# A change to a kernel

A Trainium2 kernel in raw Bass. Each change is traced through the code before it is run; then its result is given, and at the end why.

## The inputs

From the reference program:

~~~python
kernel_name = 'mk_adaln_attn_ffn_d1_seqx_r4_61bf44'
~~~

The reference program's inputs, by name, type and shape:

~~~text
x: float32 [32, 64, 256]
itok_B_0_7: int32 [32]
itok_B_0_8: int32 [32]
L0_cond_weight: float32 [8, 256, 256]
L0_cond_bias: float32 [8, 256]
L0_attn_Wq: float32 [256, 256]
L0_attn_bq: float32 [256]
L0_attn_Wk: float32 [256, 256]
L0_attn_bk: float32 [256]
L0_attn_Wv: float32 [256, 256]
L0_attn_bv: float32 [256]
L0_attn_Wo: float32 [256, 256]
L0_attn_bo: float32 [256]
L0_attn_alpha: float32 [16, 5]
L0_attn_phi: float32 [16, 5]
L0_attn_temperature: float32 [1]
L0_attn_gamma: float32 [256]
L0_attn_beta: float32 [256]
L0_cond2_W1: float32 [10, 256, 64]
L0_cond2_b1: float32 [10, 64]
L0_cond2_W2: float32 [10, 64, 256]
L0_cond2_b2: float32 [10, 256]
L0_cond2_gamma: float32 [10, 256]
L0_cond2_beta: float32 [10, 256]
L0_ffn_wf: float32 [256, 256]
L0_ffn_uf: float32 [256, 256]
L0_ffn_bf: float32 [256]
L0_ffn_wi: float32 [256, 256]
L0_ffn_ui: float32 [256, 256]
L0_ffn_bi: float32 [256]
L0_ffn_wc: float32 [256, 256]
L0_ffn_uc: float32 [256, 256]
L0_ffn_bc: float32 [256]
L0_ffn_wo: float32 [256, 256]
L0_ffn_uo: float32 [256, 256]
L0_ffn_bo: float32 [256]
L0_ffn_in_c: float32 [256]
~~~

## The kernel

This version passes the check below. Parts that the changes do not touch are left out, as marked.

~~~python
import math
from contextlib import ExitStack
import concourse.bass as bass
from concourse import mybir
P = 128
F32 = mybir.dt.float32
I32 = mybir.dt.int32
ALU = mybir.AluOpType
ACT = mybir.ActivationFunctionType
B, L, D = 32, 64, 256
KC = D // P
H, HD = 16, 16
SIZES = (4, 8, 8, 8, 4)
NG = len(SIZES)
FIRST = [sum(SIZES[:g]) for g in range(NG + 1)]
GROUP = [g for g in range(NG) for _ in range(SIZES[g])]
GB = max(SIZES)
NT = GB * L
HC = H // KC
NP = H // 2
PC = NP // KC
QB = GB // 2
PB = 4
NQ = B // PB
NR = PB * L
SLOTS = 3
HV = HD + 1
TB = 2
A = 64
NF = 5
FREQS = (31.0, 37.0, 41.0, 43.0, 47.0)
NSUB, NLANG = 8, 10
EPS_LN, EPS_W = 1e-5, 1e-10
GATES = 3
WC_COLS = KC * D + KC
WA_COLS = KC * A + 2 * KC
W2_COLS = D + 1
TURN_BITS = 20
TURN = float(1 << TURN_BITS)
PI_LOW = 3.1415925
ROUND = 1.5 * 2.0 ** 23
TWO_PI_HI = 6.28125
TWO_PI_LO = 2 * math.pi - TWO_PI_HI
C_BQ, C_BK = 0, 2
C_TEMP = 4
C_ALPHA = 5
C_PHI = C_ALPHA + NP * NF
C_COLS = C_PHI + NP * NF
GCOLS = GATES * P
ON_ACT = [2, 2, 3, 3, 3, 4, 3, 4, 3, 4, 3, 4, 3, 4, 3, 4, 3, 4, 3, 4, 3, 4, 3, 4, 3, 4, 3, 4, 3, 3, 3, 2]
ACT_BEFORE = [sum(ON_ACT[:n]) for n in range(B + 1)]
SCORE_AT = [NP * L * (GB - SIZES[0])] + [0] * (NG - 1)
UCOLS = NP * L
SCORES_FIRST = [True] + [False] * (NG - 1)
BIAS_BY_DVE = ()
BY_PE = (0, 1, 2, 6, 7)
BY_DVE = (3, 4, 5)
TAIL = (0, 3, 1, 4, 2, 5, 6, 7)
def pairs_of(n):
    per = NP // SIZES[GROUP[n]]
    k = n - FIRST[GROUP[n]]
    return range(k * per, (k + 1) * per)
def unit_at(n):
    g = GROUP[n]
    return SCORE_AT[g] + (n - FIRST[g]) * UCOLS
def score_tiles(g, c):
    return FIRST[g] + c * SIZES[g] // 2
def tiles_for(n):
    g = GROUP[n]
    c, k = divmod(pairs_of(n)[-1], PC)
    return score_tiles(g, c) + SIZES[g] // 2 - 1 + k // 2
def last_unit_in(lo, hi, g):
    return max((m + 1 for m in range(FIRST[g]) if unit_at(m) < hi and unit_at(m) + UCOLS > lo), default=0)
def wait(eng, sem, value):
    if value > 0:
        eng.wait_ge(sem, value)
def build(nc, x_in, xt_in, ids_in, small_in, cond_in, down_in, up_in, up_b_in, rows_in, bo_in, wq_in, wk_in, wv_in, bv_in, wo_in,
          gate_w_in, gate_u_in, gate_b_in, c0_in, c0t_in, wout_in, uout_in, eye_in, out):
    with ExitStack() as ctx:
        def sb(name, shape, dt=F32):
            return ctx.enter_context(nc.sbuf_tensor(name, shape, dt))
        def pb(name, shape, dt=F32):
            return ctx.enter_context(nc.psum_tensor(name, shape, dt))
        def sem(name):
            return ctx.enter_context(nc.semaphore(name))
# ... lines 86 to 98 left out
        gate_w = sb("gate_w", [P, KC, 2, GCOLS])
        gate_u = sb("gate_u", [P, KC, 2, GCOLS])
        gate_b = sb("gate_b", [P, GCOLS])
        wout = sb("wout", [P, KC, D])
        uout = sb("uout", [P, KC, D])
# ... lines 104 to 112 left out
        qT = sb("qT", [P, KC, NT])
        kT = sb("kT", [P, KC, NT])
        qm = sb("qm", [P, GB, 2, 2, L])
# ... lines 116 to 137 left out
        cst = sb("cst", [P, P])
        cT = sb("cT", [P, KC, L])
# ... lines 140 to 148 left out
        small_s, ids_s, eye_s, qk_s, attention_s, rest_s = sem("small_in"), sem("ids_in"), sem("eye_in"), sem("qk_in"), sem("attention_in"), sem("rest_in")
        setup_pool, setup_dve, setup_link = sem("setup_pool"), sem("setup_dve"), sem("setup_link")
        scaled, centred = sem("scaled"), sem("centred")
# ... lines 152 to 154 left out
        q_done, q_ready, qm_loaded = sem("q_done"), sem("q_ready"), sem("qm_loaded")
        k_done, k_ready, v_done, v_ready = sem("k_done"), sem("k_ready"), sem("v_done"), sem("v_ready")
        s_done, s_copied = sem("s_done"), sem("s_copied")
# ... lines 158 to 165 left out
        row_centred, bias_added, mask_part, mask_ready, qm_dve, qm_act = sem("row_centred"), sem("bias_added"), sem("mask_part"), sem("mask_ready"), sem("qm_dve"), sem("qm_act")
# ... lines 167 to 175 left out
        rest_consts = ((rows, rows_in), (wout, wout_in), (gate_w, gate_w_in), (gate_u, gate_u_in), (gate_b, gate_b_in), (cst, c0_in),
                       (cT, c0t_in), (uout, uout_in))
        block = ctx.enter_context(nc.Block())
        def scal(col):
            return small[:, col:col + 1]
        def halves(j):
            return ((u * L, 2 * j + u) for u in range(2))
        def unit(n):
            return sc[:, unit_at(n):unit_at(n) + UCOLS]
        def pair_in(n, p):
            w = SIZES[GROUP[n]] * L
            lo = (p - pairs_of(n)[0]) * w
            return slice(lo, lo + w)
        def part(q):
            return slice(2 * q, 2 * q + 2)
        def chunks(q):
            return pr[:, q % 2, :].rearrange("p (c n) -> p c n", c=KC)
        def tiles(q):
            return pr[:, q % 2, :].rearrange("p (u d) -> p u d", d=D)
        banks = {0: pf[:, 0, :], 1: pf[:, 1, :], 2: pav[:, :], 6: pr[:, 0, :], 7: pr[:, 1, :]}
        def flat(ap):
            return ap.rearrange("p u d -> p (u d)")
        @block.sync
        def _(sp):
            def load_x(g):
                wait(sp, y_ready, g)
                n = SIZES[g] * L
                sp.dma_start(xg[:, :, 0:n], x_in[:, :, FIRST[g] * L:FIRST[g] * L + n]).then_inc(x_loaded, 16)
            def load_cond(g, j):
                wait(sp, y_ready, g)
                for b in (2 * j, 2 * j + 1):
                    s = sp.value_load(ids[0:1, FIRST[g] + b:FIRST[g] + b + 1], min_val=0, max_val=NSUB - 1)
                    sp.dma_start(wc[:, b, :], cond_in[bass.ds(s, 1)].rearrange("a p n -> p (a n)")).then_inc(wc_loaded[j], 16)
            def load_rest(q):
                s2 = q % 2
                wait(sp, z_ready, q - 1)
                sp.dma_start(xt[:, s2], xt_in[part(q)].rearrange("u p d -> p u d")).then_inc(xt_loaded[s2], 16)
                for b in range(PB):
                    half = slice(b % 2 * L, b % 2 * L + L)
                    s = sp.value_load(ids[0:1, B + q * PB + b:B + q * PB + b + 1], min_val=0, max_val=NLANG - 1)
                    sp.dma_start(wa[:, s2, b, :], down_in[bass.ds(s, 1)].rearrange("a p n -> p (a n)")).then_inc(rest_loaded[s2], 16)
                    sp.dma_start(w2[half, s2, b // 2, :], up_in[bass.ds(s, 1)].rearrange("a p n -> p (a n)")).then_inc(rest_loaded[s2], 16)
                    sp.dma_start(b2[half, s2, b // 2, :], up_b_in[bass.ds(s, 1)].rearrange("a p n -> p (a n)")).then_inc(rest_loaded[s2], 16)
            def spread_q(g, c):
                sp.wait_ge(q_ready, g * KC + c + 1)
                wait(sp, s_done, score_tiles(g, c) // 2)
                for h in range(HC):
                    r = slice(HD * h, HD * h + HD)
                    sp.dma_start(qm[r, 0:SIZES[g], h % 2, h % 4 // 2, :],
                                 qT[r, c, 0:SIZES[g] * L].rearrange("p (b n) -> p b n", n=L)).then_inc(qm_loaded, 16)
            def load_attention_consts():
                for dst, src in attention_consts:
                    sp.dma_start(dst[:], src).then_inc(attention_s, 16)
            def load_rest_consts():
                for dst, src in rest_consts:
                    sp.dma_start(dst[:], src).then_inc(rest_s, 16)
            def store(k):
                q = TAIL[k]
                sp.wait_ge(tail_out, k + 1)
                sp.dma_start(out[part(q)].rearrange("u p d -> p u d"), go[:, part(q)]).then_inc(stored, 16)
# ... lines 236 to 239 left out
            sp.wait_ge(ids_s, 16)
            load_cond(0, 0)
            sp.dma_start(wq[:], wq_in).then_inc(qk_s, 16)
            sp.dma_start(wk[:], wk_in).then_inc(qk_s, 16)
            load_attention_consts()
            load_rest_consts()
            spread_q(0, 1)
            load_x(1)
            load_cond(1, 0)
            load_cond(1, 1)
            load_cond(1, 2)
            load_cond(1, 3)
            load_rest(0)
# ... lines 253 to 290 left out
        def _(pool):
            def rooted(dst, src, sem):
                pool.tensor_scalar(dst, src, EPS_LN, None, ALU.add).then_inc(pool_link, 1)
                links[0] += 1
                pool.wait_ge(pool_link, links[0])
                pool.tensor_tensor(dst, dst, mhalf[:, :], ALU.pow).then_inc(sem, 1)
            def deviation_out(q):
                pool.wait_ge(sq_ready, q + 1)
                rooted(rs[:, q % 2, :], var[:, q % 2, :], std_ready)
            def deviation_adapted(q):
                pool.wait_ge(stat_ready, q + 1)
                rooted(rs2[:, q % 2, :], mv[:, q % 2, :, 1:2].rearrange("p j o -> p (j o)"), dev_ready)
            links = [0]
            pool.memset(qm[:], 0.0).then_inc(setup_pool, 1)
            pool.memset(ones[:, :], 1.0).then_inc(setup_pool, 1)
            pool.memset(vz[:], 0.0).then_inc(setup_pool, 1)
            pool.wait_ge(setup_pool, 3)
            for u in range(2):
                pool.memset(vz[u * L:(u + 1) * L, :, :, u, HD:HV].rearrange("p b k o -> p (b k) o"), 1.0).then_inc(setup_pool, 1)
            pool.wait_ge(setup_pool, 5)
            pool.memset(mhalf[:, :], -0.5).then_inc(setup_pool, 1)
            pool.wait_ge(setup_pool, 6)
            deviation_out(0)
            deviation_adapted(0)
            deviation_out(1)
            deviation_adapted(1)
            deviation_out(2)
            deviation_adapted(2)
            deviation_out(3)
            deviation_adapted(3)
            deviation_out(4)
# ... lines 322 to 329 left out
        def _(pe):
            def project(dst, w, src, oc, n, sem):
                for kc in range(KC):
                    mm = pe.matmul(dst[:, 0:n], w[:, kc, oc * P:(oc + 1) * P], src[:, kc, 0:n],
                                   start=(kc == 0), stop=(kc == KC - 1))
                mm.then_inc(sem, 1)
            def turn(dst, src, nj, sem):
                for c in range(KC):
                    for j in range(nj):
                        mm = pe.transpose(dst[:, c, j * P:(j + 1) * P], src[:, j, c * P:(c + 1) * P], eye[:, :])
                mm.then_inc(sem, 1)
            def condition(q, h):
                g = GROUP[q * PB]
                j = 2 * q - FIRST[g] // 2 + h
                if j == 0:
                    pe.wait_ge(x_loaded, g * 16 + 16)
                    wait(pe, s_copied, FIRST[g])
                pe.wait_ge(wc_loaded[j], 32 * sum(SIZES[k] > 2 * j for k in range(g + 1)))
                for kc in range(KC):
                    for row, b in halves(j):
                        mm = pe.matmul(pft[row:row + L, j, :], xg[:, kc, b * L:(b + 1) * L], wc[:, b, kc * D:(kc + 1) * D],
                                       start=(kc == 0), stop=(kc == KC - 1))
                mm.then_inc(cond_done, 1)
            def turn_tokens(g):
                pe.wait_ge(tok_ready, FIRST[g + 1] // PB)
                turn(pf, ytok, SIZES[g] // 2, ty_done)
            def queries(g, c):
                pe.wait_ge(y_ready, g + 1)
                if g == 0:
                    pe.wait_ge(qk_s, 32)
                wait(pe, q_ready, g * KC + c)
                if c == 1 and SCORES_FIRST[g]:
                    pe.wait_ge(s_copied, FIRST[g] + SIZES[g] // 2)
                project(pf[:, 0, :], wq, yT, c, SIZES[g] * L, q_done)
            def keys(g, c):
                pe.wait_ge(y_ready, g + 1)
                wait(pe, k_ready, g * KC + c)
                project(pf[:, 1, :], wk, yT, c, SIZES[g] * L, k_done)
            def values(q, h):
                g = GROUP[q * PB]
                if q == 0 and h == 0:
                    pe.wait_ge(attention_s, 16 * len(attention_consts))
                    pe.wait_ge(setup_pool, 5)
                pe.wait_ge(s_copied, FIRST[g] + SIZES[g] // 2)
                pe.wait_ge(k_ready, g * KC + KC)
                pvw = pf[:].rearrange("p c (b n) -> p (c b) n", n=P)
                for b in range(q * PB - FIRST[g] + 2 * h, q * PB - FIRST[g] + 2 * h + 2):
                    for kc in range(KC):
                        for u in range(2):
                            mm = pe.matmul(pvw[u * L:(u + 1) * L, b, :], yT[:, kc, b * L:(b + 1) * L], wv[:, kc, u, :],
                                           start=(kc == 0), stop=(kc == KC - 1))
                mm.then_inc(v_done, 1)
            def scores(m):
                g = GROUP[2 * m]
                c, h = divmod(m - FIRST[g] // 2, SIZES[g] // 4)
                if 2 * m == FIRST[g]:
                    pe.wait_ge(k_ready, g * KC + (1 if SCORES_FIRST[g] else KC))
                if c == 1 and h == 0:
                    pe.wait_ge(v_ready, g + 1)
                if h == 0:
                    if m == 0:
                        pe.wait_ge(qm_dve, 1)
                        pe.wait_ge(qm_act, 1)
                    wait(pe, qm_loaded, (g * KC + c) * 16 * HC)
                wait(pe, s_copied, 2 * m)
                for k in range(PB):
                    b = h * PB + k
                    for u in range(2):
                        for r in range(2):
                            mm = pe.matmul(pf[u * L:(u + 1) * L, r, k * P:(k + 1) * P], kT[r * L:(r + 1) * L, c, b * L:(b + 1) * L],
                                           qm[r * L:(r + 1) * L, b, u, :, :], start=True, stop=True)
                mm.then_inc(s_done, 1)
            def weighted(n):
                g = GROUP[n]
                nb, fill = SIZES[g], 2 * NP // SIZES[g]
                pe.wait_ge(w_ready, n + 1)
                if n == FIRST[g]:
                    pe.wait_ge(v_ready, g + 1)
                if n % 2 == 0:
                    wait(pe, att_ready, n // 2)
                for p in pairs_of(n):
                    at = unit(n)[:, pair_in(n, p)]
                    for b in range(nb):
                        r = slice(b % 2 * L, b % 2 * L + L)
                        col = (b // 2 * fill + p % fill) * 2 * HV
                        mm = pe.matmul(pav[r, col:col + 2 * HV], at[:, b * L:(b + 1) * L], vz[:, b, p, :, :].rearrange("p u d -> p (u d)"),
                                       start=True, stop=True)
                mm.then_inc(pv_done, 1)
            def turned(q):
                g = GROUP[q * PB]
                pe.wait_ge(att_ready, FIRST[g + 1] // 2)
                wait(pe, go_kept, q - 1)
                j = 2 * q - FIRST[g] // 2
                turn(chunks(q), atq[:, j:j + 2], 2, at_done)
            def output_projection(q, j):
                pe.wait_ge(at_ready, q + 1)
                if q == 0:
                    pe.wait_ge(centred, 1)
                own = q in BIAS_BY_DVE
                if j == 0 and not own:
                    pe.matmul(pr[:, q % 2, :], ones[:, :], bo[:, :], start=True, stop=True)
                for kc in range(KC):
                    mm = pe.matmul(tiles(q)[:, j, :], stage[:, q % 2, kc, j * P:(j + 1) * P], wo[:, kc, :],
                                   start=(own and j == 0 and kc == 0), stop=(kc == KC - 1), skip_group_check=True)
                mm.then_inc(o_done, 1)
            def turn_residual(q):
                pe.wait_ge(x1_ready, q + 1)
                turn(chunks(q), x1[:, part(q)], 2, rt_done)
            def adapter_down(q):
                pe.wait_ge(rt_ready, q + 1)
                pe.wait_ge(rest_loaded[q % 2], (q // 2 + 1) * 48 * PB)
                for j in range(2):
                    for kc in range(KC):
                        for row, b in halves(j):
                            mm = pe.matmul(pr[row:row + L, q % 2, j * L:(j + 1) * L], wa[:, q % 2, b, kc * A:(kc + 1) * A],
                                           stage[:, q % 2, kc, b * L:(b + 1) * L], start=(kc == 0), stop=(kc == KC - 1))
                mm.then_inc(down_done, 1)
            def adapter_up(q):
                pe.wait_ge(h_ready, q + 1)
                for j in range(2):
                    for row, b in halves(j):
                        mm = pe.matmul(tiles(q)[row:row + L, j, :], hT[row:row + A, q % 2, j, :], w2[row:row + A, q % 2, j, 0:D],
                                       start=True, stop=True)
                mm.then_inc(up_done, 1)
            def turn_normed(q):
                pe.wait_ge(n_ready, q + 1)
                norm = stage[:, q % 2].rearrange("p c (u d) -> p (c u) d", d=D)
                turn(chunks(q), norm, 2, nt_done)
            def input_gates(n, kc):
                q, t = n // PB, n % PB
                if t == 0:
                    pe.wait_ge(z_ready, q + 1)
                if n == 0:
                    pe.wait_ge(scaled, 2)
                pe.wait_ge(bias_set, n + 1)
                for u in range(2):
                    pe.matmul(pg[n % 2][u * L:(u + 1) * L, 0:GCOLS], zT[:, q % 2, kc, t * L:(t + 1) * L], gate_w[:, kc, u, :],
                              start=False, stop=(kc == KC - 1), skip_group_check=True)
            def state_gates(n):
                wait(pe, ct_ready, n)
                for kc in range(KC):
                    for u in range(2):
                        mm = pe.matmul(pg[n % 2][u * L:(u + 1) * L, 0:GCOLS], cT[:, kc, :], gate_u[:, kc, u, :],
                                       start=False, stop=(kc == KC - 1), skip_group_check=True)
                mm.then_inc(gate_done, 1)
            def state_turned(n):
                pe.wait_ge(c_ready, n + 1)
                pe.transpose(pct[:, :], cst[:, :], eye[:, :]).then_inc(ct_done, 1)
            def output_part(q, j):
                pe.wait_ge(z_ready, q + 1)
                for kc in range(KC):
                    mm = pe.matmul(tiles(q)[:, j, :], zT[:, q % 2, kc, j * P:(j + 1) * P], wout[:, kc, :],
                                   start=(kc == 0 and j == 0), stop=(kc == KC - 1), skip_group_check=True)
                if j == 1:
                    mm.then_inc(go_done, 1)
            def output_kept(q, j):
                pe.wait_ge(go_kept, q + 1)
                pe.wait_ge(s_copied, B)
                if q == 2:
                    pe.wait_ge(att_ready, B // 2)
                pe.matmul(banks[q][:, j * D:(j + 1) * D], eye[:, :], go[:, 2 * q + j, :], start=(j == 0), stop=True, skip_group_check=True)
            def state_output():
                pe.wait_ge(ct_ready, B)
                for row in (0, L):
                    for kc in range(KC):
                        mm = pe.matmul(pg[0][row:row + L, 0:D], cT[:, kc, :], uout[:, kc, :], start=(kc == 0), stop=(kc == KC - 1))
                mm.then_inc(hoc_done, 1)
            def output_sum(q):
                pe.wait_ge(hoc_ready, 1)
                pe.matmul(banks[q], eye[:, :], hoc[:, :].rearrange("p (o d) -> p o d", o=1).to_broadcast([P, 2, D]),
                          start=False, stop=True, skip_group_check=True).then_inc(tail_pe, 1)
# ... lines 501 to 506 left out
            turn_tokens(0)
            queries(0, 0)
            keys(0, 0)
            scores(0)
            queries(0, 1)
            keys(0, 1)
            values(0, 0)
            values(0, 1)
            weighted(0)
            weighted(1)
            scores(1)
            weighted(2)
            weighted(3)
            condition(1, 0)
            condition(1, 1)
            condition(2, 0)
            condition(2, 1)
            turn_tokens(1)
# ... lines 525 to 822 left out
        def _(act):
            def tokens(q):
                g = GROUP[q * PB]
                h = 2 * q - FIRST[g] // 2
                act.wait_ge(cond_done, FIRST[g + 1] // 2)
                act.activation(ytok[:, h:h + 2, :], pft[:, h:h + 2, :], ACT.Copy).then_inc(tok_ready, 1)
            def queries(g, c):
                n = SIZES[g] * L
                if c == 0:
                    wait(act, qm_loaded, (g * KC - 1) * 16 * HC)
                act.wait_ge(q_done, g * KC + c + 1)
                act.activation(qT[:, c, 0:n], pf[:, 0, 0:n], ACT.Identity, scale=qs[:, 0:1], bias=bqs[:, c:c + 1]).then_inc(q_ready, 1)
            def keys(g, c):
                n = SIZES[g] * L
                act.wait_ge(k_done, g * KC + c + 1)
                if g > 0:
                    act.wait_ge(s_done, score_tiles(g - 1, c + 1) // 2)
                act.activation(kT[:, c, 0:n], pf[:, 1, 0:n], ACT.Identity, bias=scal(C_BK + c)).then_inc(k_ready, 1)
            def mask_queries():
                act.wait_ge(q_ready, 1)
                act.wait_ge(setup_pool, 1)
                act.wait_ge(mask_ready, 1)
                nb = SIZES[0]
                for u in range(2):
                    op = act.activation(qm[:, 0:nb, u, 1, :], qT[:, 0, 0:nb * L].rearrange("p (b n) -> p b n", n=L),
                                        ACT.Identity, scale=mask[:, 1, u:u + 1])
                op.then_inc(qm_act, 1)
            def copy_scores(n):
                g, r = GROUP[n], n % 2
                nb = SIZES[g]
                c, h = divmod(n // 2 - FIRST[g] // 2, nb // 4)
                lo = SCORE_AT[g] + (c * PC + 2 * r) * nb * L
                wait(act, pv_done, last_unit_in(lo, lo + 2 * nb * L, g))
                act.wait_ge(s_done, n // 2 + 1)
                act.activation(sc[:, lo:lo + 2 * nb * L].rearrange("p (k b n) -> p b k n", k=2, n=L)[:, h * PB:(h + 1) * PB],
                               pf[:, r, :].rearrange("p (b k n) -> p b k n", b=PB, k=2), ACT.Copy).then_inc(s_copied, 1)
            def angle(n, f):
                if f == NF - ON_ACT[n]:
                    act.wait_ge(s_copied, tiles_for(n))
                    wait(act, score_ready, n - (SLOTS - 1))
                for p in pairs_of(n):
                    r = pair_in(n, p)
                    op = act.activation(ang[:, n % SLOTS, f, r], unit(n)[:, r], ACT.Identity,
                                        scale=TURN / FREQS[f], bias=phase[:, p * NF + f:p * NF + f + 1])
                op.then_inc(angle_act, 1)
            def sines(n, load):
                if load:
                    act.preload_act_table_set("silu_and_others")
                act.wait_ge(angle_ready, n + 1)
                a = ang[:, n % SLOTS, :, :].rearrange("p f n -> p (f n)")
                act.activation(a.bitcast(F32), a, ACT.Sin, scale=2 * PI_LOW / TURN, bias=qs[:, 3:4]).then_inc(sine_ready, 1)
            def weights(n, load):
                if load:
                    act.preload_act_table_set("sigmoid_and_others")
                act.wait_ge(score_ready, n + 1)
                act.activation(unit(n), unit(n), ACT.Sigmoid).then_inc(w_ready, 1)
            def turned(q):
                act.wait_ge(at_done, q + 1)
                act.activation(stage[:, q % 2], chunks(q), ACT.Copy).then_inc(at_ready, 1)
            def squares(q):
                act.wait_ge(o_done, 2 * q + 2)
                if q in BIAS_BY_DVE:
                    act.wait_ge(bias_added, BIAS_BY_DVE.index(q) + 1)
                for j in range(2):
                    op = act.activation(x1[:, 2 * q + j, :], tiles(q)[:, j, :], ACT.Square, scale=1.0 / math.sqrt(D),
                                        accum_out=var[:, q % 2, j:j + 1])
                op.then_inc(sq_ready, 1)
            def residual_turned(q):
                act.wait_ge(rt_done, q + 1)
                act.activation(stage[:, q % 2], chunks(q), ACT.Copy).then_inc(rt_ready, 1)
            def keep_output_part(q):
                act.wait_ge(go_done, q + 1)
                act.activation(flat(go[:, part(q)]), pr[:, q % 2, :], ACT.Copy).then_inc(go_kept, 1)
            def gate_bias(n):
                act.activation(pg[n % 2][:, 0:GCOLS], gate_b[:, :], ACT.Copy).then_inc(bias_set, 1)
            def gates(n):
                act.wait_ge(gate_done, n + 1)
                act.activation(gat[:, :], pg[n % 2][:, 0:GCOLS], ACT.Tanh).then_inc(gate_ready, 1)
                if n + 2 < B:
                    act.wait_ge(gate_ready, n + 1)
                    gate_bias(n + 2)
            def tail_tanhed(k):
                q = TAIL[k]
                if q in BY_PE:
                    act.wait_ge(tail_pe, BY_PE.index(q) + 1)
                    src = banks[q]
                else:
                    act.wait_ge(tail_sum, BY_DVE.index(q) + 1)
                    src = flat(go[:, part(q)])
                act.activation(flat(go[:, part(q)]), src, ACT.Tanh).then_inc(tail_tanh, 1)
            def halved():
                act.wait_ge(rest_s, 16 * len(rest_consts))
                sig = slice(0, 2 * P)
                act.activation(gate_w[:, :, :, sig], gate_w[:, :, :, sig], ACT.Copy, scale=0.5)
                act.activation(gate_b[:, sig], gate_b[:, sig], ACT.Copy, scale=0.5).then_inc(scaled, 1)
                act.activation(gate_u[:, :, :, sig], gate_u[:, :, :, sig], ACT.Copy, scale=0.25)
                act.activation(gate_u[:, :, :, 2 * P:GCOLS], gate_u[:, :, :, 2 * P:GCOLS], ACT.Copy, scale=0.5)
                act.activation(uout[:], uout[:], ACT.Copy, scale=0.5)
                act.activation(cst[:, :], cst[:, :], ACT.Copy, scale=2.0)
                act.activation(cT[:], cT[:], ACT.Copy, scale=2.0).then_inc(scaled, 1)
                act.wait_ge(scaled, 2)
                for n in range(2):
                    gate_bias(n)
            act.wait_ge(ids_s, 16)
            for j in range(1, SIZES[0] // 2):
                for b in (2 * j, 2 * j + 1):
                    s = act.value_load(ids[0:1, b:b + 1], min_val=0, max_val=NSUB - 1)
                    act.dma_start(wc[:, b, :], cond_in[bass.ds(s, 1)].rearrange("a p n -> p (a n)")).then_inc(wc_loaded[j], 16)
            act.preload_act_table_set("silu_and_others")
            act.wait_ge(small_s, 16)
            act.wait_ge(setup_dve, 1)
            tokens(0)
            queries(0, 0)
            keys(0, 0)
            mask_queries()
            copy_scores(0)
            copy_scores(1)
            queries(0, 1)
            keys(0, 1)
            angle(0, 3)
            angle(0, 4)
            sines(0, True)
            weights(0, True)
            angle(1, 3)
            angle(1, 4)
            sines(1, True)
            weights(1, True)
            copy_scores(2)
            copy_scores(3)
            angle(2, 2)
            angle(2, 3)
            angle(2, 4)
            sines(2, True)
            weights(2, True)
            angle(3, 2)
# ... lines 958 to 964 left out
            keys(1, 0)
            queries(1, 1)
            keys(1, 1)
            turned(0)
            squares(0)
            residual_turned(0)
            halved()
            keep_output_part(0)
            gates(0)
            gates(1)
            gates(2)
            gates(3)
            copy_scores(4)
# ... lines 978 to 1235 left out
        def _(dve):
            done = [0]
            def setup(ins):
                done[0] += 1
                ins.then_inc(setup_link, 1)
                dve.wait_ge(setup_link, done[0])
# ... lines 1242 to 1262 left out
            dve.wait_ge(setup_dve, 1)
            def centre_output_weights():
                dve.wait_ge(attention_s, 16 * len(attention_consts))
                dve.tensor_reduce(wom[:, :], wo[:], mybir.AxisListType.X, ALU.add).then_inc(setup_link, 1)
                setup(dve.tensor_reduce(bom[:, :], bo[:, 0:D], mybir.AxisListType.X, ALU.add))
                done[0] += 1
                dve.wait_ge(setup_link, done[0])
                dve.tensor_scalar(wom[:, :], wom[:, :], -1.0 / D, None, ALU.mult).then_inc(setup_link, 1)
                setup(dve.tensor_scalar(bom[:, :], bom[:, :], -1.0 / D, None, ALU.mult))
                done[0] += 1
                dve.wait_ge(setup_link, done[0])
                for kc in range(KC):
                    dve.tensor_scalar(wo[:, kc, :], wo[:, kc, :], wom[:, kc:kc + 1], None, ALU.add)
                dve.tensor_scalar(bo[:, :], bo[:, :], bom[:, :], None, ALU.add).then_inc(centred, 1)
            def mask_queries():
                dve.wait_ge(q_ready, 1)
                dve.wait_ge(setup_pool, 1)
                dve.wait_ge(mask_ready, 1)
                nb = SIZES[0]
                for u in range(2):
                    op = dve.tensor_scalar(qm[:, 0:nb, u, 0, :], qT[:, 0, 0:nb * L].rearrange("p (b n) -> p b n", n=L),
                                           mask[:, 0, u:u + 1], None, ALU.mult)
                op.then_inc(qm_dve, 1)
            def conditioned(g):
                n, nb = SIZES[g] * L, SIZES[g]
                dve.wait_ge(ty_done, g + 1)
                bias = wc[:, 0:nb, KC * D:KC * D + KC].rearrange("p b (c o) -> p c b o", o=1).to_broadcast([P, KC, nb, L])
                dve.tensor_tensor(yT[:, :, 0:n].rearrange("p c (b n) -> p c b n", n=L),
                                  pf[:, :, 0:n].rearrange("p c (b n) -> p c b n", n=L), bias, ALU.add).then_inc(y_ready, 1)
            def values(g):
                nb = SIZES[g]
                if g == 0:
                    dve.wait_ge(setup_pool, 5)
                dve.wait_ge(v_done, FIRST[g + 1] // 2)
                wait(dve, pv_done, FIRST[g])
                vw = pf[:].rearrange("p c (b k d) -> p (c b) k d", k=NP, d=HD)
                for u in range(2):
                    r = slice(u * L, (u + 1) * L)
                    bias = bv[r, :].rearrange("p (o k d) -> p o k d", o=1, d=HD).to_broadcast([L, nb, NP, HD])
                    op = dve.tensor_tensor(vz[r, 0:nb, :, u, 0:HD], vw[r, 0:nb], bias, ALU.add)
                op.then_inc(v_ready, 1)
            def angle(n, f):
                if f == 0:
                    dve.wait_ge(s_copied, tiles_for(n))
                    wait(dve, score_ready, n - (SLOTS - 1))
                for p in pairs_of(n):
                    r = pair_in(n, p)
                    op = dve.tensor_scalar(ang[:, n % SLOTS, f, r], unit(n)[:, r], TURN / FREQS[f],
                                           phase[:, p * NF + f:p * NF + f + 1], ALU.mult, ALU.add)
                op.then_inc(angle_raw, 1)
            def wrap(n):
                dve.wait_ge(angle_raw, NF * (n + 1) - ACT_BEFORE[n + 1])
                dve.wait_ge(angle_act, ACT_BEFORE[n + 1])
                a = ang[:, n % SLOTS, :, :].rearrange("p f n -> p (f n)")
                dve.tensor_scalar(a, a, (1 << TURN_BITS) - 1, None, ALU.bitwise_and).then_inc(angle_ready, 1)
            def add_sine(n, f):
                if f == 0:
                    dve.wait_ge(sine_ready, n + 1)
                else:
                    dve.wait_ge(score_part, n * (NF - 1) + f)
                for p in pairs_of(n):
                    r = pair_in(n, p)
                    amp = scal(C_ALPHA + p * NF + f)
                    sine = ang[:, n % SLOTS, f, r].bitcast(F32)
                    if f == 0:
                        op = dve.tensor_scalar(unit(n)[:, r], sine, amp, None, ALU.mult)
                    else:
                        op = dve.scalar_tensor_tensor(out=unit(n)[:, r], in0=sine, scalar=amp, in1=unit(n)[:, r], op0=ALU.mult, op1=ALU.add)
                op.then_inc(score_ready if f == NF - 1 else score_part, 1)
            def divided(m):
                g = GROUP[2 * m]
                k, qb, hs = m - FIRST[g] // 2, SIZES[g] // 2, 32 // SIZES[g]
                units = pav[:, 0:16 * HV].rearrange("p (q h d) -> p q h d", q=qb, d=HV)
                dens = pav[:, 0:16 * HV].rearrange("p (h d) -> p h d", d=HV)[:, :, HD:HV]
                dve.wait_ge(pv_done, 2 * m + 2)
                wait(dve, att_ready, m)
                if k == 0:
                    wait(dve, at_done, FIRST[g] // PB)
                dve.tensor_scalar(rden[:, :], dens.rearrange("p h o -> p (h o)"), EPS_W, None, ALU.add).then_inc(att_part, 1)
                dve.wait_ge(att_part, 2 * m + 1)
                dve.reciprocal(rden[:, :], rden[:, :]).then_inc(att_part, 1)
                dve.wait_ge(att_part, 2 * m + 2)
                dve.tensor_tensor(atq[:, 0:qb, hs * HD * k:hs * HD * (k + 1)].rearrange("p q (h d) -> p q h d", d=HD), units[:, :, :, 0:HD],
                                  rden[:, :].rearrange("p (q h o) -> p q h o", q=qb, o=1).to_broadcast([P, qb, hs, HD]),
                                  ALU.mult).then_inc(att_ready, 1)
            links = [0]
            def link(ins):
                links[0] += 1
                ins.then_inc(rest_link, 1)
                dve.wait_ge(rest_link, links[0])
            def centre_output_row():
                dve.wait_ge(rest_s, 16 * len(rest_consts))
                link(dve.tensor_reduce(rowm[:, :], rows[:, 3, :], mybir.AxisListType.X, ALU.add))
                link(dve.tensor_scalar(rowm[:, :], rowm[:, :], -1.0 / D, None, ALU.mult))
                dve.tensor_scalar(rows[:, 3, :], rows[:, 3, :], rowm[:, :], None, ALU.add).then_inc(row_centred, 1)
            def row(k):
                return rows[:, k:k + 1, :].to_broadcast([P, 2, D])
            def shifted(q):
                if q == 0:
                    dve.wait_ge(rest_s, 16 * len(rest_consts))
                dve.wait_ge(xt_loaded[q % 2], (q // 2 + 1) * 16)
                dve.tensor_tensor(xt[:, q % 2], xt[:, q % 2], row(1), ALU.add).then_inc(xt_ready, 1)
            def output_bias(q):
                dve.wait_ge(o_done, 2 * q + 2)
                dve.wait_ge(row_centred, 1)
                dve.tensor_tensor(tiles(q), tiles(q), row(3), ALU.add).then_inc(bias_added, 1)
            def residual(q):
                dve.wait_ge(std_ready, q + 1)
                for j in range(2):
                    op = dve.scalar_tensor_tensor(out=x1[:, 2 * q + j, :], in0=tiles(q)[:, j, :], scalar=rs[:, q % 2, j:j + 1], in1=rows[:, 0, :],
                                                  op0=ALU.mult, op1=ALU.mult)
                op.then_inc(x1_part, 1)
            def residual_added(q):
                dve.wait_ge(x1_part, q + 1)
                dve.wait_ge(xt_ready, q + 1)
                dve.tensor_tensor(x1[:, part(q)], x1[:, part(q)], xt[:, q % 2], ALU.add).then_inc(x1_ready, 1)
            def hidden(q):
                dve.wait_ge(down_done, q + 1)
                link(dve.tensor_tensor(hT[:, q % 2], pr[:, q % 2, 0:2 * L].rearrange("p (j n) -> p j n", n=L),
                                       w2[:, q % 2, :, D:D + 1].to_broadcast([P, 2, L]), ALU.add))
                dve.tensor_scalar(hT[:, q % 2], hT[:, q % 2], 0.0, None, ALU.max).then_inc(h_ready, 1)
            def base(q):
                dve.wait_ge(rest_loaded[q % 2], (q // 2 + 1) * 48 * PB)
                dve.wait_ge(x1_ready, q + 1)
                dve.tensor_tensor(b2[:, q % 2], x1[:, part(q)], b2[:, q % 2], ALU.add).then_inc(base_ready, 1)
            def adapted(q):
                dve.wait_ge(base_ready, q + 1)
                dve.wait_ge(up_done, q + 1)
                dve.tensor_tensor(b2[:, q % 2], tiles(q), b2[:, q % 2], ALU.add).then_inc(x2_ready, 1)
            def moments(q):
                dve.wait_ge(x2_ready, q + 1)
                for j in range(2):
                    op = dve.bn_stats(stat[:, q % 2, j, :], b2[:, q % 2, j, :])
                link(op)
                for j in range(2):
                    op = dve.bn_aggr(mv[:, q % 2, j, :], stat[:, q % 2, j, :])
                op.then_inc(stat_ready, 1)
            def normalise(q):
                dve.wait_ge(dev_ready, q + 1)
                norm = stage[:, q % 2].rearrange("p c (u d) -> p (c u) d", d=D)
                for j in range(2):
                    op = dve.tensor_scalar(norm[:, j, :], b2[:, q % 2, j, :], mv[:, q % 2, j, 0:1], rs2[:, q % 2, j:j + 1],
                                           ALU.subtract, ALU.mult)
                op.then_inc(n_ready, 1)
            def of_language(q, k):
                col = KC * A + KC * k
                return wa[:, q % 2, :, col:col + KC].rearrange("p b (c o) -> p c b o", o=1).to_broadcast([P, KC, PB, L])
            def modulated(q):
                dve.wait_ge(nt_done, q + 1)
                wait(dve, gate_done, PB * (q - 1))
                wait(dve, z_ready, q - 1)
                wait(dve, go_done, q - 1)
                z = zT[:, q % 2].rearrange("p c (b n) -> p c b n", n=L)
                dve.tensor_tensor(z, chunks(q).rearrange("p c (b n) -> p c b n", n=L), of_language(q, 0), ALU.mult).then_inc(z_part, 1)
            def shifted_language(q):
                dve.wait_ge(z_part, q + 1)
                z = zT[:, q % 2].rearrange("p c (b n) -> p c b n", n=L)
                dve.tensor_tensor(z, z, of_language(q, 1), ALU.add).then_inc(z_ready, 1)
            def cell_step(n):
                dve.wait_ge(gate_ready, n + 1)
                dve.scalar_tensor_tensor(out=fc[:, 0, :], in0=gat[:, 0:P], scalar=1.0, in1=cst[:, :],
                                         op0=ALU.add, op1=ALU.mult).then_inc(cell, 1)
                dve.scalar_tensor_tensor(out=fc[:, 1, :], in0=gat[:, P:2 * P], scalar=1.0, in1=gat[:, 2 * P:3 * P],
                                         op0=ALU.add, op1=ALU.mult).then_inc(cell, 1)
                dve.wait_ge(cell, 2 * n + 2)
                dve.scalar_tensor_tensor(out=cst[:, :], in0=fc[:, 0, :], scalar=0.5, in1=fc[:, 1, :],
                                         op0=ALU.mult, op1=ALU.add).then_inc(c_ready, 1)
            def state_copy(n):
                dve.wait_ge(ct_done, n + 1)
                dve.tensor_copy(cT[:].rearrange("p c n -> p (c n)"), pct[:, :]).then_inc(ct_ready, 1)
            def state_output():
                dve.wait_ge(hoc_done, 1)
                dve.tensor_tensor(hoc[:, :], pg[0][:, 0:D], rows[:, 2, :], ALU.add).then_inc(hoc_ready, 1)
            def tail_added(q):
                dve.wait_ge(go_kept, q + 1)
                dve.wait_ge(hoc_ready, 1)
                dve.tensor_tensor(go[:, part(q)], go[:, part(q)], hoc[:, :].rearrange("p (o d) -> p o d", o=1).to_broadcast([P, 2, D]),
                                  ALU.add).then_inc(tail_sum, 1)
            def tail_residual(k):
                q = TAIL[k]
                dve.wait_ge(tail_tanh, k + 1)
                dve.tensor_tensor(go[:, part(q)], go[:, part(q)], x1[:, part(q)], ALU.add).then_inc(tail_out, 1)
            conditioned(0)
            mask_queries()
            values(0)
            centre_output_weights()
            angle(0, 0)
            angle(0, 1)
            angle(0, 2)
            wrap(0)
            add_sine(0, 0)
            add_sine(0, 1)
# ... lines 1455 to 1461 left out
            add_sine(1, 0)
            add_sine(1, 1)
            add_sine(1, 2)
            add_sine(1, 3)
            add_sine(1, 4)
            divided(0)
            angle(2, 0)
            angle(2, 1)
            wrap(2)
            add_sine(2, 0)
            add_sine(2, 1)
            add_sine(2, 2)
            add_sine(2, 3)
# ... lines 1475 to 1875 left out
_OUT = (B * L // P, P, D)
def kernel(**inputs):
# ... lines 1878 to 1881 left out
    def chunked(w):
        o, i = w.shape
        return w.T.reshape(i // P, P, o).transpose(1, 0, 2)
    def cols(v):
        return v.reshape(KC, P).T
# ... lines 1887 to 1891 left out
    def by_pair(v):
        v = v.reshape(NP, 2, NF).transpose(1, 0, 2).reshape(2, 1, NP * NF)
        return np.broadcast_to(v, (2, L, NP * NF)).reshape(P, NP * NF)
# ... lines 1895 to 1903 left out
    def gate_cols(ws):
        w = np.stack([chunked(w).reshape(P, KC, 2, P) for w in ws], axis=3)
        return w.reshape(P, KC, 2, GATES * P)
    gate_b = np.stack([a["L0_ffn_" + n].reshape(2, P) for n in ("bf", "bi", "bc")], axis=1).reshape(2, 1, GATES * P)
    arrays = {
        "x": x, "xt": xt, "ids": ids, "small": small, "cond": cond, "down": down, "up": up,
        "up_b": np.broadcast_to(a["L0_cond2_b2"][:, None, :], (NLANG, L, D)), "rows_of": rows_of,
        "bo": np.tile(a["L0_attn_bo"].reshape(1, D), (1, 2)),
# ... lines 1912 to 1922 left out
    for name, v in arrays.items():
        v = np.ascontiguousarray(v)
        feeds[f"in_{name}"] = v
        args.append(nc.dram_tensor(f"in_{name}", v.shape, mybir.dt.from_np(v.dtype), kind="ExternalInput").ap())
    args.append(nc.dram_tensor("out_t", _OUT, F32, kind="ExternalOutput").ap())
# ... lines 1928 to 1932 left out
~~~

## The check

Each version is built for the chip and then run in the instruction-level simulator with its race detector on. The run must end, and the outputs must be finite and agree with the reference within bounds. A version can fail by a data race, a semaphore race, a deadlock, NaN or inf, wrong values, a read of memory that it has not written, or a refusal by the build. The simulator fills memory that was never written with NaN and refuses most reads of bytes that still belong to an earlier tile.

## Change 1, to the kernel above

~~~diff
--- before.py
+++ after.py
@@ -243,7 +243,6 @@
             sp.dma_start(wk[:], wk_in).then_inc(qk_s, 16)
             load_attention_consts()
             load_rest_consts()
-            spread_q(0, 1)
             load_x(1)
             load_cond(1, 0)
             load_cond(1, 1)
@@ -300,6 +299,16 @@
             def deviation_adapted(q):
                 pool.wait_ge(stat_ready, q + 1)
                 rooted(rs2[:, q % 2, :], mv[:, q % 2, :, 1:2].rearrange("p j o -> p (j o)"), dev_ready)
+            def halved():
+                pool.wait_ge(rest_s, 16 * len(rest_consts))
+                sig = slice(0, 2 * P)
+                pool.tensor_scalar(gate_b[:, sig], gate_b[:, sig], 0.5, None, ALU.mult).then_inc(scaled, 1)
+                pool.tensor_scalar(gate_w[:, :, :, sig], gate_w[:, :, :, sig], 0.5, None, ALU.mult)
+                pool.tensor_scalar(gate_u[:, :, :, sig], gate_u[:, :, :, sig], 0.25, None, ALU.mult)
+                pool.tensor_scalar(gate_u[:, :, :, 2 * P:GCOLS], gate_u[:, :, :, 2 * P:GCOLS], 0.5, None, ALU.mult)
+                pool.tensor_scalar(uout[:], uout[:], 0.5, None, ALU.mult)
+                pool.tensor_scalar(cst[:, :], cst[:, :], 2.0, None, ALU.mult)
+                pool.tensor_scalar(cT[:], cT[:], 2.0, None, ALU.mult).then_inc(scaled, 1)
             links = [0]
             pool.memset(qm[:], 0.0).then_inc(setup_pool, 1)
             pool.memset(ones[:, :], 1.0).then_inc(setup_pool, 1)
@@ -312,6 +321,7 @@
             pool.wait_ge(setup_pool, 6)
             deviation_out(0)
             deviation_adapted(0)
+            halved()
             deviation_out(1)
             deviation_adapted(1)
             deviation_out(2)
@@ -344,6 +354,7 @@
                 if j == 0:
                     pe.wait_ge(x_loaded, g * 16 + 16)
                     wait(pe, s_copied, FIRST[g])
+                    wait(pe, v_ready, g)
                 pe.wait_ge(wc_loaded[j], 32 * sum(SIZES[k] > 2 * j for k in range(g + 1)))
                 for kc in range(KC):
                     for row, b in halves(j):
@@ -370,7 +381,7 @@
                 if q == 0 and h == 0:
                     pe.wait_ge(attention_s, 16 * len(attention_consts))
                     pe.wait_ge(setup_pool, 5)
-                pe.wait_ge(s_copied, FIRST[g] + SIZES[g] // 2)
+                pe.wait_ge(s_copied, FIRST[g] + SIZES[g] // (1 if SCORES_FIRST[g] else 2))
                 pe.wait_ge(k_ready, g * KC + KC)
                 pvw = pf[:].rearrange("p c (b n) -> p (c b) n", n=P)
                 for b in range(q * PB - FIRST[g] + 2 * h, q * PB - FIRST[g] + 2 * h + 2):
@@ -385,19 +396,21 @@
                 if 2 * m == FIRST[g]:
                     pe.wait_ge(k_ready, g * KC + (1 if SCORES_FIRST[g] else KC))
                 if c == 1 and h == 0:
-                    pe.wait_ge(v_ready, g + 1)
-                if h == 0:
-                    if m == 0:
-                        pe.wait_ge(qm_dve, 1)
-                        pe.wait_ge(qm_act, 1)
-                    wait(pe, qm_loaded, (g * KC + c) * 16 * HC)
+                    pe.wait_ge(k_ready, g * KC + KC)
+                    if not SCORES_FIRST[g]:
+                        pe.wait_ge(v_ready, g + 1)
+                if h == 0 and g == 0:
+                    pe.wait_ge(qm_dve, c + 1)
+                    pe.wait_ge(qm_act, c + 1)
+                if h == 0 and g > 0:
+                    pe.wait_ge(qm_loaded, ((g - 1) * KC + c + 1) * 16 * HC)
                 wait(pe, s_copied, 2 * m)
                 for k in range(PB):
                     b = h * PB + k
                     for u in range(2):
                         for r in range(2):
                             mm = pe.matmul(pf[u * L:(u + 1) * L, r, k * P:(k + 1) * P], kT[r * L:(r + 1) * L, c, b * L:(b + 1) * L],
-                                           qm[r * L:(r + 1) * L, b, u, :, :], start=True, stop=True)
+                                           qm[r * L:(r + 1) * L, b + (c * PB if g == 0 else 0), u, :, :], start=True, stop=True)
                 mm.then_inc(s_done, 1)
             def weighted(n):
                 g = GROUP[n]
@@ -510,11 +523,11 @@
             scores(0)
             queries(0, 1)
             keys(0, 1)
-            values(0, 0)
-            values(0, 1)
             weighted(0)
             weighted(1)
             scores(1)
+            values(0, 0)
+            values(0, 1)
             weighted(2)
             weighted(3)
             condition(1, 0)
@@ -829,7 +842,9 @@
             def queries(g, c):
                 n = SIZES[g] * L
                 if c == 0:
-                    wait(act, qm_loaded, (g * KC - 1) * 16 * HC)
+                    wait(act, qm_loaded, (g - 1) * KC * 16 * HC)
+                    if g == 1:
+                        act.wait_ge(qm_dve, KC)
                 act.wait_ge(q_done, g * KC + c + 1)
                 act.activation(qT[:, c, 0:n], pf[:, 0, 0:n], ACT.Identity, scale=qs[:, 0:1], bias=bqs[:, c:c + 1]).then_inc(q_ready, 1)
             def keys(g, c):
@@ -838,13 +853,13 @@
                 if g > 0:
                     act.wait_ge(s_done, score_tiles(g - 1, c + 1) // 2)
                 act.activation(kT[:, c, 0:n], pf[:, 1, 0:n], ACT.Identity, bias=scal(C_BK + c)).then_inc(k_ready, 1)
-            def mask_queries():
-                act.wait_ge(q_ready, 1)
+            def mask_queries(c):
+                act.wait_ge(q_ready, c + 1)
                 act.wait_ge(setup_pool, 1)
                 act.wait_ge(mask_ready, 1)
                 nb = SIZES[0]
                 for u in range(2):
-                    op = act.activation(qm[:, 0:nb, u, 1, :], qT[:, 0, 0:nb * L].rearrange("p (b n) -> p b n", n=L),
+                    op = act.activation(qm[:, c * PB:c * PB + nb, u, 1, :], qT[:, c, 0:nb * L].rearrange("p (b n) -> p b n", n=L),
                                         ACT.Identity, scale=mask[:, 1, u:u + 1])
                 op.then_inc(qm_act, 1)
             def copy_scores(n):
@@ -910,17 +925,8 @@
                     act.wait_ge(tail_sum, BY_DVE.index(q) + 1)
                     src = flat(go[:, part(q)])
                 act.activation(flat(go[:, part(q)]), src, ACT.Tanh).then_inc(tail_tanh, 1)
-            def halved():
-                act.wait_ge(rest_s, 16 * len(rest_consts))
-                sig = slice(0, 2 * P)
-                act.activation(gate_w[:, :, :, sig], gate_w[:, :, :, sig], ACT.Copy, scale=0.5)
-                act.activation(gate_b[:, sig], gate_b[:, sig], ACT.Copy, scale=0.5).then_inc(scaled, 1)
-                act.activation(gate_u[:, :, :, sig], gate_u[:, :, :, sig], ACT.Copy, scale=0.25)
-                act.activation(gate_u[:, :, :, 2 * P:GCOLS], gate_u[:, :, :, 2 * P:GCOLS], ACT.Copy, scale=0.5)
-                act.activation(uout[:], uout[:], ACT.Copy, scale=0.5)
-                act.activation(cst[:, :], cst[:, :], ACT.Copy, scale=2.0)
-                act.activation(cT[:], cT[:], ACT.Copy, scale=2.0).then_inc(scaled, 1)
-                act.wait_ge(scaled, 2)
+            def first_biases():
+                act.wait_ge(scaled, 1)
                 for n in range(2):
                     gate_bias(n)
             act.wait_ge(ids_s, 16)
@@ -934,7 +940,7 @@
             tokens(0)
             queries(0, 0)
             keys(0, 0)
-            mask_queries()
+            mask_queries(0)
             copy_scores(0)
             copy_scores(1)
             queries(0, 1)
@@ -947,6 +953,7 @@
             angle(1, 4)
             sines(1, True)
             weights(1, True)
+            mask_queries(1)
             copy_scores(2)
             copy_scores(3)
             angle(2, 2)
@@ -968,7 +975,7 @@
             turned(0)
             squares(0)
             residual_turned(0)
-            halved()
+            first_biases()
             keep_output_part(0)
             gates(0)
             gates(1)
@@ -1274,13 +1281,13 @@
                 for kc in range(KC):
                     dve.tensor_scalar(wo[:, kc, :], wo[:, kc, :], wom[:, kc:kc + 1], None, ALU.add)
                 dve.tensor_scalar(bo[:, :], bo[:, :], bom[:, :], None, ALU.add).then_inc(centred, 1)
-            def mask_queries():
-                dve.wait_ge(q_ready, 1)
+            def mask_queries(c):
+                dve.wait_ge(q_ready, c + 1)
                 dve.wait_ge(setup_pool, 1)
                 dve.wait_ge(mask_ready, 1)
                 nb = SIZES[0]
                 for u in range(2):
-                    op = dve.tensor_scalar(qm[:, 0:nb, u, 0, :], qT[:, 0, 0:nb * L].rearrange("p (b n) -> p b n", n=L),
+                    op = dve.tensor_scalar(qm[:, c * PB:c * PB + nb, u, 0, :], qT[:, c, 0:nb * L].rearrange("p (b n) -> p b n", n=L),
                                            mask[:, 0, u:u + 1], None, ALU.mult)
                 op.then_inc(qm_dve, 1)
             def conditioned(g):
@@ -1443,8 +1450,7 @@
                 dve.wait_ge(tail_tanh, k + 1)
                 dve.tensor_tensor(go[:, part(q)], go[:, part(q)], x1[:, part(q)], ALU.add).then_inc(tail_out, 1)
             conditioned(0)
-            mask_queries()
-            values(0)
+            mask_queries(0)
             centre_output_weights()
             angle(0, 0)
             angle(0, 1)
@@ -1465,6 +1471,8 @@
             add_sine(1, 3)
             add_sine(1, 4)
             divided(0)
+            mask_queries(1)
+            values(0)
             angle(2, 0)
             angle(2, 1)
             wrap(2)
~~~

### Trace

1. The hunks, in order.
   - SP program: `spread_q(0, 1)` is removed (`qT`, `qm`, `qm_loaded`).
   - Pool: a new `halved()` (`rest_s`, `scaled`; `gate_b`, `gate_w`, `gate_u`, `uout`, `cst`, `cT`), called after `deviation_adapted(0)`.
   - PE `condition`: an added `wait(pe, v_ready, g)`.
   - PE `values`: the `s_copied` threshold becomes `FIRST[g] + SIZES[g]` for group 0.
   - PE `scores`: for c == 1 it waits on `k_ready`, and on `v_ready` only outside group 0. Group 0 waits on `qm_dve` and `qm_act` at c + 1, later groups on a renumbered `qm_loaded`. The `qm` index is shifted by `c * PB` in group 0.
   - PE program: `values(0, 0)` and `values(0, 1)` move from before `weighted(0)` to after `scores(1)`.
   - ACT: `queries` thresholds, `mask_queries(c)`, `halved` replaced by `first_biases`, and a call `mask_queries(1)` after `weights(1, True)`.
   - DVE: `mask_queries(c)`. `values(0)` moves from after the first masking to after `divided(0)` and `mask_queries(1)`.

2. Removed spread. Group 0 chunk 1 used HC = 16 // 2 = 8 DMAs, 128 increments of `qm_loaded`. For g = 1, c = 0 the new wait is ((0)*2+0+1)*16*8 = 128, the first spread that remains. The old wait was (1*2+0)*128 = 256, made of one group 0 spread and one group 1 spread. The counts agree. ACT `queries(1, 0)` now has (1-1)*2*128 = 0, so no DMA wait, and uses `qm_dve` >= 2, because DVE still reads `qT` for both masks. ACT's own reads of `qT` are waited for: `scores(1)` waits `qm_act` >= 2, and ACT's `copy_scores(2)` waits `s_done` >= 2 from `scores(1)` before `queries(1, 0)`. For g = 2 it waits 256, both spreads of group 1. This closes.

3. Pool `halved`. All operands are SBUF tensors, and the Trainium skill bars GpSimd only from PSUM (PSUM page). `rest_s` at 16*8 = 128 covers the eight loads. The first increment of `scaled` follows `gate_b`, and ACT `first_biases` needs only `gate_b`, at 1. PE `input_gates` asks for 2, attached to the last instruction. Each instruction scales its tensor in place, so no Pool instruction reads partitions another core wrote in a preceding one. Whether an increment on the last instruction covers the earlier, unsignalled ones for every core is less plain, but these steps come after `deviation_adapted(0)`, which needs `stat_ready` >= 1, far into the run.

4. Masked queries. `qm` is [P, GB=8, 2, 2, L] and group 0 has nb = 4. Chunk 0 fills b = 0..3 and chunk 1 fills b = 4..7. `scores(0)`: c, h = divmod(0, 1) = 0, 0, so b runs 0..3. `scores(1)`: c = 1, h = 0, so b + 4 runs 4..7, the last legal index being 7. Each engine writes its own slot of `qm`'s fourth index (DVE 0, ACT 1) for both u. Pool's memset of `qm` precedes through `setup_pool` >= 1. The waits at c + 1 give 1 and then 2. A write of slots 4..7 while `scores(0)` reads 0..3 touches different bytes. This closes.

5. PE order in group 0. Is every wait met by something earlier or on an independent engine? The new list is `scores(0)`, `queries(0, 1)`, `keys(0, 1)`, `weighted(0)`, `weighted(1)`, `scores(1)`, `values(0, 0)`, `values(0, 1)`.
   - `scores(0)` gives `s_done` = 1, and ACT `copy_scores(0)` and `(1)` give `s_copied` = 2.
   - `queries(0, 1)` asks for `q_ready` >= 1 and `s_copied` >= 0 + 4 // 2 = 2. Both are met.
   - `keys(0, 1)` asks for `k_ready` >= 1. ACT then drains both projections.
   - `weighted(0)` first executes `pe.wait_ge(w_ready, n + 1)`, value 1. `tiles_for(0)`: `pairs_of(0)` is 0..1, so c, k = 0, 1 and the result is 0 + 2 - 1 + 0 = 1. `s_copied` is 2, so both engines can make the angles, sines and weights, and `w_ready` reaches 1.

6. Next lines of `weighted(0)`: `if n == FIRST[g]: pe.wait_ge(v_ready, g + 1)`. With n = 0, `FIRST[0]` = 0 and g = 0, PE waits for `v_ready` >= 1. The diff does not alter this wait. Who increments it? The printed increment is in DVE `values(g)`: `op = dve.tensor_tensor(vz[...], ...)`, then `op.then_inc(v_ready, 1)`. Before that, the function runs `dve.wait_ge(v_done, FIRST[g + 1] // 2)`, which is 4 // 2 = 2. `v_done` is raised once each by PE `values(0, 0)` and `values(0, 1)`, which now stand behind `weighted(0)` in the same PE program. A blocked wait in PE's stream keeps all later PE instructions from running, so `v_done` stays 0.

7. Could another path release it? DVE itself: its order is now `add_sine(1, 4)`, `divided(0)`, `mask_queries(1)`, `values(0)`. `divided(0)` waits `pv_done` >= 2, and `pv_done` is raised by `weighted(0)` and `weighted(1)`. So DVE is also held before it reaches `values(0)`. That makes a second cycle: PE needs `v_ready`, DVE needs `pv_done`, which PE has not produced. Even with the PE calls reordered, DVE could not reach `values(0)`. Lines 1455 to 1461 of the DVE program are left out, but they lie between `add_sine(0, 1)` and `add_sine(1, 0)`, and the diff shows the single moved `values(0)` call after them. The protocol counts one `v_ready` per group, so a further increment there would break the passing code's own meaning of g + 1.

8. State when everything stops. PE is in `weighted(0)` at `v_ready` >= 1. ACT goes through `weights(1, True)` and `mask_queries(1)` (`q_ready` is 2), then `copy_scores(2)` waits `s_done` >= 2 / 2 + 1 = 2. That needs `scores(1)`, behind PE's wait. DVE sits in `divided(0)`. Pool sits in `deviation_out(0)` for `sq_ready`. SP may run its prefetches and then stall. No engine can release PE.

9. Could a race be reported before that point? The accesses made before the stop are the group 0 projections, with their old waits, the `qm` writes of step 4, and the prefetch DMAs. `load_x(1)` and `load_cond(1, j)` still wait `y_ready` >= 1, and the conditioning that feeds it has read `xg` and `wc`. Removing `spread_q(0, 1)` lets SP go on sooner, but each of those loads carries its own wait. `load_rest(0)` has no prior user of its slot. `keys(0, 1)` overwrites `pf[:, 1]` after `queries(0, 1)` has passed `s_copied` >= 2 on the same queue. Nothing unordered appears. `values` at `s_copied` >= 4 and `condition` at `v_ready` >= g are never reached in a way that matters.

10. Weighing. The Pool signalling of step 3 is at most a later question. The cycle of steps 6 and 7 holds on every schedule and is met early in group 0: `weighted(0)` waits for values that only later PE instructions produce, and DVE's `values(0)` is itself behind the results of `weighted(1)`. The forecast is a deadlock.

Verdict before the run: it deadlocks (chance of passing: 2 in 100).

### Result

The version deadlocked.

~~~text
DeadlockException: Deadlock detected!
simulate(): machine quiescent with 67 timeline(s) still parked — deadlock:
  core 0 I-1404: parked on SemWait { wait: SyncWait { sync_type: semaphore, id: 144, ant_name: Some("sq_ready"), wait_mode: sem_ge_imm, wait_value: Some(1), wait_reg: None }, receive_overhead_ns: 35 }
  core 0 I-1538: parked on SemWait { wait: SyncWait { sync_type: semaphore, id: 128, ant_name: Some("v_ready"), wait_mode: sem_ge_imm, wait_value: Some(1), wait_reg: None }, receive_overhead_ns: 29 }
[cut]
~~~

## Trying a fix

Steps 6 and 7 found this: I-1538 parks at `v_ready` >= 1, and I-1404 at `sq_ready` >= 1 is Pool downstream. The message is cut. Both cycles must open: `values` before `weighted(0)` on PE, after `scores(1)` for its `s_copied` >= 4, and `values(0)` before `divided(0)` on DVE.

~~~diff
--- before.py
+++ after.py
@@ -524,9 +524,9 @@
             queries(0, 1)
             keys(0, 1)
-            weighted(0)
-            weighted(1)
             scores(1)
             values(0, 0)
             values(0, 1)
+            weighted(0)
+            weighted(1)
             weighted(2)
             weighted(3)
@@ -1471,7 +1471,7 @@
             add_sine(1, 3)
             add_sine(1, 4)
-            divided(0)
             mask_queries(1)
             values(0)
+            divided(0)
             angle(2, 0)
             angle(2, 1)
~~~

Both second maskings depend on `q_ready` 2 and on scores already produced. They release `scores(1)`, then `copy_scores(2)` and `copy_scores(3)`, both `values` calls, `v_ready`, `weighted(0)` and `weighted(1)`, and last `divided(0)`. No link points back. The order brings no new buffer use. The risk is what the stop hid: the Pool `halved` with its few increments, the renumbered `qm_loaded`, and left-out program lines. The counts checked agree, so a pass is likely. Chance of passing: 84 in 100.

The patched version passed the check.

The pass confirms that moving the calls in both programs ends the stop, and that the parts behind it, Pool's `halved()` among them, satisfy the check; the patched version was not run on a chip. The patch cures the fault. It gives up `weighted(0)` and `weighted(1)` ahead of `scores(1)`, and `divided(0)` ahead of DVE's second masking. Once `scores(1)` precedes `weighted(0)`, that masking must itself precede `divided(0)`: `scores(1)` waits for `qm_dve` >= 2, and `divided(0)` waits for `pv_done` >= 2 from `weighted(1)`.

## Why change 1 failed

The deciding rule is in the code: an in-order stream cannot wait for something that its own later instruction must enable. The original passing kernel was protected by placing PE's values and DVE's `values(0)` ahead of the weighting and angles. A chip would hang too. The Trainium skill's page on debugging hangs names unsatisfiable semaphore waits as a cause (not run).

The trace in hindsight. The forecast was right. Step 6 decided it, and step 7 added the DVE cycle through `divided(0)`. Step 9 has a false sentence, which is harmless. It says "The accesses made before the stop are the group 0 projections", the `qm` writes and the prefetch DMAs. By steps 5 and 8, `scores(0)`, `copy_scores(0)` and `copy_scores(1)`, and the angle, sine and weight work of units 0 and 1 run as well.

The result shows that no race stopped the run first, and the `sq_ready` line agrees with step 8. The printed message does not show DVE's or ACT's stops, being cut. Step 7's remark on the left-out DVE lines is an inference. The patched version's pass shows that the simulator accepts step 3's Pool `halved()`, but settles nothing about the chip.

To carry over. When calls are moved within raw Bass engine programs, follow each wait to its producer and that producer's own waits across all engines. Check that none leads back to a later call on a stream already blocked.
